# A change to a kernel

A Trainium2 kernel in raw Bass. Each change is traced through the code before it is run; then its result is given, and at the end why.

## The inputs

From the reference program:

~~~python
kernel_name = 'mk_sandwich_d1_jaxref_r4_a0256f'
_drawn_inputs = setup_inputs
def setup_inputs(seed: int=0):
    np.random.seed(seed)
    _w = jnp.asarray
    def _L0_attn_setup():
        import jax, jax.numpy as jnp
        import numpy as np
        B, T, HID = (16, 128, 256)
        NH, NKV, D = (8, 4, 128)
        THETA = 10000.0
        def _rotate_half(x):
            x1, x2 = (x[..., :x.shape[-1] // 2], x[..., x.shape[-1] // 2:])
            return jnp.concatenate((-x2, x1), axis=-1)
        key = jax.random.key(seed)
        k0, k1, k2, k3, k4 = jax.random.split(key, 5)
        s = 0.02
        return {'hidden_states': jax.random.normal(k0, (B, T, HID), dtype=jnp.float32), 'Wq': s * jax.random.normal(k1, (HID, NH * D), dtype=jnp.float32), 'Wk': s * jax.random.normal(k2, (HID, NKV * D), dtype=jnp.float32), 'Wv': s * jax.random.normal(k3, (HID, NKV * D), dtype=jnp.float32), 'Wo': s * jax.random.normal(k4, (NH * D, HID), dtype=jnp.float32)}
    _L0_attn_in = _L0_attn_setup()
    def _L0_ffn_setup():
        import jax, jax.numpy as jnp
        import numpy as np
        N_EXPERTS = 8
        TOP_K = 2
        D_MODEL = 256
        HIDDEN = 1024
        ROUTED_H = 256
        BATCH, SEQ = (2, 1024)
        key = jax.random.key(seed)
        ks = jax.random.split(key, 8)
        std = 0.02
        return {'x': jax.random.normal(ks[0], (BATCH, SEQ, D_MODEL), dtype=jnp.float32), 'w12': std * jax.random.normal(ks[1], (N_EXPERTS, 2 * ROUTED_H, D_MODEL), dtype=jnp.float32), 'w3': std * jax.random.normal(ks[2], (N_EXPERTS, D_MODEL, ROUTED_H), dtype=jnp.float32), 'shared_w1': std * jax.random.normal(ks[3], (HIDDEN, D_MODEL), dtype=jnp.float32), 'shared_w2': std * jax.random.normal(ks[4], (HIDDEN, D_MODEL), dtype=jnp.float32), 'shared_w3': std * jax.random.normal(ks[5], (D_MODEL, HIDDEN), dtype=jnp.float32), 'router_w': std * jax.random.normal(ks[6], (N_EXPERTS, D_MODEL), dtype=jnp.float32), 'expert_bias': jnp.zeros((N_EXPERTS,), dtype=jnp.float32)}
    _L0_ffn_in = _L0_ffn_setup()
    _d = {'L0_attn_hidden_states': _L0_attn_in['hidden_states'], 'L0_attn_Wq': _L0_attn_in['Wq'], 'L0_attn_Wk': _L0_attn_in['Wk'], 'L0_attn_Wv': _L0_attn_in['Wv'], 'L0_attn_Wo': _L0_attn_in['Wo'], 'L0_ffn_w12': _L0_ffn_in['w12'], 'L0_ffn_w3': _L0_ffn_in['w3'], 'L0_ffn_shared_w1': _L0_ffn_in['shared_w1'], 'L0_ffn_shared_w2': _L0_ffn_in['shared_w2'], 'L0_ffn_shared_w3': _L0_ffn_in['shared_w3'], 'L0_ffn_router_w': _L0_ffn_in['router_w'], 'L0_ffn_expert_bias': _L0_ffn_in['expert_bias']}
    _x0 = _d['L0_attn_hidden_states']
    _d['L0_attn_hidden_states'] = jax.random.normal(jax.random.fold_in(jax.random.key(seed), 1), (16, 512, 256), dtype=_x0.dtype)
    del _x0
    return _d
def setup_inputs(seed=0):
    import zlib
    import numpy as np
    out = dict(_drawn_inputs(seed))
    spreads = {'L0_ffn_expert_bias': (0.0, 0.1)}
    factors = {}
    for name, (base, spread) in spreads.items():
        noise = np.random.default_rng([zlib.crc32(name.encode()), seed]).standard_normal(out[name].shape)
        drawn = base * np.exp(spread * noise) if base else spread * noise
        out[name] = jnp.asarray(drawn.astype(out[name].dtype))
    for name, factor in factors.items():
        out[name] = (out[name] * factor).astype(out[name].dtype)
    return out
~~~

## The kernel

This version passes the check below. Parts that the changes do not touch are left out, as marked.

~~~python
from contextlib import ExitStack
import numpy as np
import concourse.bass as bass
from concourse import mybir
F32 = mybir.dt.float32
F32R = mybir.dt.float32r
BF16 = mybir.dt.bfloat16
ALU = mybir.AluOpType
ACT = mybir.ActivationFunctionType
AX_X = mybir.AxisListType.X
P = 128
B, T, C = 16, 512, 256
NH, NKV, D = 8, 4, 128
KC = C // P
NT = T // P
NP = NH // 2
# ... lines 17 to 21 left out
BLOCKS = B
# ... lines 23 to 37 left out
NU = len(UNITS)
RING_START = 5
RING_PER_BATCH = 22
RING_ROPE = (0, 7, 10, 15)
# ... lines 42 to 51 left out
def attention_phase(nc, x, wq, wk, wv, wo, router_wT, rope_tables, masks, x1, xn2, xs, logits):
    with ExitStack() as ctx:
# ... lines 54 to 59 left out
        wq_s = sb("wq_split", [P, 2, KC, NH * D], F32R)
        wk_s = sb("wk_split", [P, 2, KC, NKV * D], F32R)
        wv_s = sb("wv_split", [P, 2, KC, NKV * D], F32R)
        wo_s = sb("wo_split", [P, 2, NH, C], F32R)
        wq_in = sb("wq_in", [P, KC, NH * D])
        wkv_in = sb("wkv_in", [P, 2, KC, NKV * D])
# ... lines 66 to 81 left out
        x2_mv = sb("x2_mv", [P, NT, 2])
        x2_rstd = sb("x2_rstd", [P, NT])
        x2_vare = sb("x2_vare", [P, NT])
        xnT = sb("xnT", [P, 2, KC, T], F32R)
        stats = sb("stats", [P, NT, 6])
        mv = sb("mv", [P, NT, 2])
        rstd = sb("rstd", [P, NT])
        vare = sb("vare", [P, NT])
# ... lines 90 to 97 left out
        v_s = sb("v_split", [P, 2, NT, NKV * D], F32R)
# ... lines 99 to 120 left out
        ln_mv = sem("ln_mv")
        ln_vare = sem("ln_vare")
        ln_rstd = sem("ln_rstd")
# ... lines 124 to 134 left out
        x2_mvs = sem("x2_mvs")
        x2_ve = sem("x2_ve")
        x2_rs = sem("x2_rs")
# ... lines 138 to 168 left out
        def ring_unit(b, offset):
            return ring_base(b) + offset, ring[(RING_START + offset) % 2]
        block = ctx.enter_context(nc.Block())
        @block.sync
        def _(sp):
# ... lines 174 to 184 left out
            def work(b, first, last):
# ... lines 186 to 188 left out
                if not first:
# ... lines 190 to 192 left out
                if not first:
# ... lines 194 to 204 left out
        def _(pe):
            def transpose_xn(b_next, unit0, bank_of):
                pe.wait_ge(xn_ready, b_next + 1)
                for k in range(KC):
                    wait_if_any(pe, ring_free, unit0 + k - 1)
# ... lines 210 to 212 left out
            def project_pair(j, p, unit, bank):
                wait_if_any(pe, ring_free, unit - 1)
                w, head = (wk_s, p) if j == 0 else (wq_s, 2 * p + j - 1)
                n = 0
                for a, c in PASSES:
                    for k in range(KC):
                        mm = pe.matmul(bank[:], w[:, a, k, head * D:(head + 1) * D], xnT[:, c, k, :],
# ... lines 220 to 222 left out
            def project_v(i, unit, bank):
                pe.wait_ge(ring_free, unit - 1)
                n = 0
                for a, c in PASSES:
                    for k in range(KC):
                        mm = pe.matmul(bank[:], xnT[:, a, k, i * P:(i + 1) * P], wv_s[:, c, k, :],
# ... lines 229 to 231 left out
            def scores(b, p, u):
                g = b * (NP * NU) + p * NU + u
                pair = b * NP + p
                pe.wait_ge(kq_lo, pair * 3 + (3 if any(h for h, _, _ in UNITS[u]) else 2))
                wait_if_any(pe, exp_ready, g - 1)
                bank = s_ps[(p * NU + u) % 2]
                for h, i, c0 in UNITS[u]:
                    keys = (i + 1) * P
                    for n, (a, c) in enumerate(PASSES):
                        pe.matmul(bank[:, c0:c0 + keys], kq[:, p % 2, 1 + h, a, i * P:(i + 1) * P],
                                  kq[:, p % 2, 0, c, 0:keys], start=(n == 0), stop=False)
                    mm = pe.matmul(bank[:, c0 + i * P:c0 + keys], ident_bf[:], causal_bf[:], start=False, stop=True)
                mm.then_inc(scores_ready, 1)
            def transposes(b, p, u):
                g = b * (NP * NU) + p * NU + u
                pe.wait_ge(probs_ready, g + 1)
                wait_if_any(pe, pT_lo, g)
                for h, i, c0 in UNITS[u]:
                    for j in range(i + 1):
                        c = c0 + j * P
                        mm = pe.transpose(t_ps[:, c:c + P], probs[:, u, c:c + P], ident)
                mm.then_inc(pT_full, 1)
            def values(b, p, h):
                n = b * NH + 2 * p + h
                pair = b * NP + p
                pe.wait_ge(pT_lo, (pair + 1) * NU)
                if p == 0:
                    pe.wait_ge(ring_free, ring_base(b) + RING_V + NT)
                wait_if_any(pe, oT_lo, n)
                for j in range(NT):
                    for m, (a, c) in enumerate(PASSES):
                        mm = pe.matmul(o_ps[:, j * P:T], v_s[:, a, j, p * D:(p + 1) * D], pT[:, c, h, j, j * P:T],
                                       start=(j == 0 and m == 0), stop=(j == NT - 1 and m == 2))
                mm.then_inc(o_full, 1)
            def out_projection(b, p, h):
                n = b * NH + 2 * p + h
                pe.wait_ge(oT_lo, n + 1)
                if p == 0 and h == 0:
                    wait_if_any(pe, yn_ready, b)
                for i in range(NT):
                    for m, (a, c) in enumerate(PASSES):
                        mm = pe.matmul(y_ps[i // 2][:, (i % 2) * C:(i % 2 + 1) * C],
                                       oT[:, a, h, i * P:(i + 1) * P], wo_s[:, c, 2 * p + h, :],
                                       start=(p == 0 and h == 0 and m == 0 and i % 2 == 0),
                                       stop=(p == NP - 1 and h == 1 and m == 2), skip_group_check=True)
                mm.then_inc(y_full, 1)
            def transpose_xn2(b, unit0, bank0):
                pe.wait_ge(xn2_ready, b + 1)
                for k in range(KC):
                    pe.wait_ge(ring_free, unit0 + k - 1)
                    for i in range(NT):
                        mm = pe.transpose(ring[(bank0 + k) % 2][:, i * P:(i + 1) * P], xn2_sb[:, i, k * P:(k + 1) * P],
                                          ident)
                    mm.then_inc(ring_full, 1)
            def route(unit0, bank0):
                for n in range(2):
                    pe.wait_ge(ring_free, unit0 + 2)
                    for i in range(2 * n, 2 * n + 2):
                        for k in range(KC):
                            mm = pe.matmul(ring[(bank0 + n) % 2][:, (i % 2) * NE:(i % 2 + 1) * NE],
                                           xn2T[:, k, i * P:(i + 1) * P], router_w[:, k, :],
                                           start=(k == 0), stop=(k == KC - 1))
                    mm.then_inc(ring_full, 1)
            def work(b, first, last):
                router = RING_ROUTER_LAST if last else RING_ROUTER
                for p in range(NP):
                    more = not (last and p == NP - 1)
                    before = not (first and p == 0)
                    pb, pp = (b, p - 1) if p else (b - 1, NP - 1)
                    def project(j):
                        if more:
                            if j == 0 and p == NP - 1:
                                pe.wait_ge(ring_free, ring_base(b) + RING_XT + KC)
                            project_pair(j, (p + 1) % NP, *ring_unit(b, RING_ROPE[p] + j))
                    def project_values(i):
                        if p == 0:
                            project_v(i, *ring_unit(b, RING_V + i))
                    scores(b, p, 0)
                    if before:
                        transposes(pb, pp, 3)
                    project(0)
                    scores(b, p, 1)
                    if before:
                        transposes(pb, pp, 4)
                    project(1)
# ... lines 317 to 325 stand in the diff
                    project_values(0)
                    if p == 3 and not first:
                        transpose_xn2(b - 1, ring_base(b) + router, RING_START + router)
                    if before:
                        out_projection(pb, pp, 0)
                    project_values(1)
                    scores(b, p, 4)
                    transposes(b, p, 2)
                    project_values(2)
                    if p == 2 and not last:
                        transpose_xn(b + 1, ring_unit(b, RING_XT)[0], lambda k: ring_unit(0, RING_XT + k)[1])
                    if before:
                        out_projection(pb, pp, 1)
                    project_values(3)
                    if p == 3 and not first:
                        route(ring_base(b) + router, RING_START + router)
            pe.wait_ge(consts_loaded, 48)
            transpose_xn(0, 0, lambda k: ring[k % 2])
            pe.wait_ge(masks_ready, 2)
            pe.wait_ge(w_lo, 2)
            pe.wait_ge(ring_free, KC)
            for j in range(3):
                project_pair(j, 0, KC + j, ring[(KC + j) % 2])
            pe.wait_ge(w_lo, 4)
            batches(pe, work)
            for u in (3, 4):
                transposes(B - 1, NP - 1, u)
            for h in range(2):
                values(B - 1, NP - 1, h)
            for h in range(2):
                out_projection(B - 1, NP - 1, h)
            end = ring_base(B - 1) + RING_ROUTER_END
            transpose_xn2(B - 1, end, RING_START + RING_ROUTER_END)
            route(end, RING_START + RING_ROUTER_END)
        @block.scalar
        def _(act):
            def high_part(out, in_):
                return act.activation(out, in_, ACT.Copy)
            def exponentials(b, p, u):
                g = b * (NP * NU) + p * NU + u
                act.wait_ge(max_ready, g + 1)
                for n, (h, i, c0) in enumerate(UNITS[u]):
                    keys = (i + 1) * P
                    ex = act.activation(probs[:, u, c0:c0 + keys], s_ps[(p * NU + u) % 2][:, c0:c0 + keys], ACT.Exp,
                                        bias=neg_max[:, u, n:n + 1], accum_out=row_sum[:, u, n:n + 1])
                ex.then_inc(exp_ready, 1)
            def normalise(b, p, u):
                g = b * (NP * NU) + p * NU + u
                act.wait_ge(inv_ready, g + 1)
                for n, (h, i, c0) in enumerate(UNITS[u]):
                    keys = (i + 1) * P
                    nm = act.activation(probs[:, u, c0:c0 + keys], probs[:, u, c0:c0 + keys], ACT.Copy,
                                        scale=row_inv[:, u, n:n + 1])
                nm.then_inc(probs_ready, 1)
            def pT_high(b, p, u):
                g = b * (NP * NU) + p * NU + u
                act.wait_ge(pT_full, g + 1)
                if u == 0:
                    wait_if_any(act, o_full, (b * NP + p) * 2)
                for h, i, c0 in UNITS[u]:
                    hi = high_part(pT[:, HI, h, 0:i + 1, i * P:(i + 1) * P],
                                   t_ps[:, c0:c0 + (i + 1) * P].rearrange("p (j t) -> p j t", t=P))
                hi.then_inc(pT_hi, 1)
            def oT_high(b, p, h):
                n = b * NH + 2 * p + h
                act.wait_ge(o_full, n + 1)
                wait_if_any(act, y_full, n - 1)
                high_part(oT[:, HI, h, :], o_ps[:]).then_inc(oT_hi, 1)
            def kq_high(pair, parity, j):
                act.wait_ge(rope_sum, pair * 3 + j + 1)
                high_part(kq[:, parity, j, HI, :], roped[:, (parity * 3 + j) % 2, :]).then_inc(kq_hi, 1)
            def v_high(b, i):
                act.wait_ge(ring_full, ring_base(b) + RING_V + i + 1)
                if i == 0:
                    wait_if_any(act, o_full, b * NH)
                high_part(v_s[:, HI, i, :], ring[(RING_START + RING_V + i) % 2][:]).then_inc(v_hi, 1)
            def xT_high(b_next, unit, k, bank):
                act.wait_ge(ring_full, unit + 1)
                high_part(xnT[:, HI, k, :], bank[:]).then_inc(xT_hi, 1)
            def work(b, first, last):
                for p in range(NP):
                    more = not (last and p == NP - 1)
                    before = not (first and p == 0)
                    pb, pp = (b, p - 1) if p else (b - 1, NP - 1)
                    def kq_next(j):
                        if more:
                            kq_high(b * NP + p + 1, (p + 1) % 2, j)
                    def v_next(i):
                        if p == 0:
                            v_high(b, i)
                    if before:
                        pT_high(pb, pp, 3)
                    exponentials(b, p, 0)
                    if before:
                        pT_high(pb, pp, 4)
                    exponentials(b, p, 1)
                    normalise(b, p, 0)
                    kq_next(0)
                    if before:
# ... lines 425 to 433 stand in the diff
                    exponentials(b, p, 3)
                    normalise(b, p, 3)
                    v_next(0)
                    v_next(1)
                    pT_high(b, p, 2)
                    exponentials(b, p, 4)
                    v_next(2)
                    if p == 2 and not last:
                        for k in range(KC):
                            xT_high(b + 1, ring_unit(b, RING_XT + k)[0], k, ring[(RING_START + RING_XT + k) % 2])
                    kq_next(2)
                    v_next(3)
                    normalise(b, p, 4)
            for k in range(KC):
                xT_high(0, k, k, ring[k % 2])
            act.wait_ge(w_loaded[0], 16)
            high_part(wk_s[:, HI], wkv_in[:, 0]).then_inc(w_hi, 1)
            act.wait_ge(w_loaded[1], 16)
            high_part(wq_s[:, HI], wq_in[:]).then_inc(w_hi, 1)
            act.wait_ge(w_loaded[2], 16)
            high_part(wv_s[:, HI], wkv_in[:, 1]).then_inc(w_hi, 1)
            act.wait_ge(w_loaded[3], 16)
            high_part(wo_s[:, HI], wo_in[:]).then_inc(w_hi, 1)
            for j in range(3):
                kq_high(0, 0, j)
            batches(act, work)
            for u in (3, 4):
                pT_high(B - 1, NP - 1, u)
            for h in range(2):
                oT_high(B - 1, NP - 1, h)
        @block.vector
        def _(dve):
            def low_part(out, in_, high):
                return dve.tensor_tensor(out, in_, high.bitcast(F32), ALU.subtract)
            def row_max(b, p, u):
                g = b * (NP * NU) + p * NU + u
                dve.wait_ge(scores_ready, g + 1)
                for n, (h, i, c0) in enumerate(UNITS[u]):
                    mx = dve.tensor_reduce(neg_max[:, u, n:n + 1], s_ps[(p * NU + u) % 2][:, c0:c0 + (i + 1) * P],
                                           AX_X, ALU.max, negate=True)
                mx.then_inc(max_ready, 1)
            def inverse(b, p, u):
                g = b * (NP * NU) + p * NU + u
                n = len(UNITS[u])
                dve.wait_ge(exp_ready, g + 1)
                dve.reciprocal(row_inv[:, u, 0:n], row_sum[:, u, 0:n]).then_inc(inv_ready, 1)
            def pT_low(b, p, u):
                g = b * (NP * NU) + p * NU + u
                dve.wait_ge(pT_hi, g + 1)
                for h, i, c0 in UNITS[u]:
                    cols = slice(i * P, (i + 1) * P)
                    lo = low_part(pT[:, LO, h, 0:i + 1, cols],
                                  t_ps[:, c0:c0 + (i + 1) * P].rearrange("p (j t) -> p j t", t=P),
                                  pT[:, HI, h, 0:i + 1, cols])
                lo.then_inc(pT_lo, 1)
            def oT_low(b, p, h):
# ... lines 490 to 506 stand in the diff
            def xT_low(b_next, k, bank):
                dve.wait_ge(xT_hi, b_next * KC + k + 1)
                low_part(xnT[:, LO, k, :], bank[:], xnT[:, HI, k, :]).then_inc(ring_free, 1)
            def ln_statistics(b_next):
                dve.wait_ge(x_loaded, (b_next + 1) * 16)
                for i in range(NT):
                    st = dve.bn_stats(stats[:, i, :], x_in[:, i, :])
                st.then_inc(ln_stats, 1)
                dve.wait_ge(x_loaded, 16)
                dve.wait_ge(ln_stats, b_next + 1)
                for i in range(NT):
                    ag = dve.bn_aggr(mv[:, i, :], stats[:, i, :])
                ag.then_inc(ln_mv, 1)
            def ln_apply(b_next):
                dve.wait_ge(ln_rstd, b_next + 1)
                for i in range(NT):
                    ap = dve.tensor_scalar(xn[:, i, :], x_in[:, i, :], mv[:, i, 0:1], rstd[:, i:i + 1],
                                           ALU.subtract, ALU.mult)
                ap.then_inc(xn_ready, 1)
            def y_of(i):
                return y_ps[i // 2][:, (i % 2) * C:(i % 2 + 1) * C]
            def y_statistics(b):
                dve.wait_ge(y_full, (b + 1) * NH)
                for i in range(NT):
                    st = dve.bn_stats(y_stats[:, i, :], y_of(i))
                st.then_inc(y_st, 1)
                dve.wait_ge(x_loaded, 16)
                dve.wait_ge(y_st, b + 1)
                for i in range(NT):
                    ag = dve.bn_aggr(y_mv[:, i, :], y_stats[:, i, :])
                ag.then_inc(y_mvs, 1)
            def y_apply(b):
                dve.wait_ge(y_rs, b + 1)
                wait_if_any(dve, x1_stored, b * 16)
                for i in range(NT):
                    ap = dve.tensor_scalar(yn[:, i, :], y_of(i), y_mv[:, i, 0:1], y_rstd[:, i:i + 1],
                                           ALU.subtract, ALU.mult)
                ap.then_inc(yn_ready, 1)
            def x2_statistics(b):
                dve.wait_ge(x1_ready, b + 1)
                for i in range(NT):
                    st = dve.bn_stats(x2_stats[:, i, :], yn[:, i, :])
                st.then_inc(x2_st, 1)
                dve.wait_ge(x_loaded, 16)
                dve.wait_ge(x2_st, b + 1)
                for i in range(NT):
                    ag = dve.bn_aggr(x2_mv[:, i, :], x2_stats[:, i, :])
                ag.then_inc(x2_mvs, 1)
            def x2_apply(b):
                dve.wait_ge(x2_rs, b + 1)
                wait_if_any(dve, xn2_stored, b * 16)
                for i in range(NT):
                    ap = dve.tensor_scalar(xn2_sb[:, i, :], yn[:, i, :], x2_mv[:, i, 0:1], x2_rstd[:, i:i + 1],
                                           ALU.subtract, ALU.mult)
                ap.then_inc(xn2_ready, 1)
            def copy_xn2T(unit0, bank0):
                for k in range(KC):
                    dve.wait_ge(ring_full, unit0 + k + 1)
                    dve.tensor_copy(xn2T[:, k, :], ring[(bank0 + k) % 2][:]).then_inc(ring_free, 1)
            def keep_logits(b, unit0, bank0):
                for n in range(2):
                    dve.wait_ge(ring_full, unit0 + n + 3)
                    tile = b * NT + 2 * n
                    to = logits[:, tile:tile + 2, :] if isinstance(b, int) else logits[:, bass.ds(tile, 2), :]
                    dve.tensor_scalar(to, ring[(bank0 + n) % 2][:, 0:2 * NE].rearrange("p (i e) -> p i e", e=NE),
                                      1.0, None, ALU.mult).then_inc(ring_free, 1)
            def work(b, first, last):
                router = RING_ROUTER_LAST if last else RING_ROUTER
                for p in range(NP):
# ... lines 576 to 595 stand in the diff
                        oT_low(pb, pp, 0)
# ... lines 597 to 606 stand in the diff
                        ln_apply(b + 1)
                    if p == 3 and not first:
                        x2_apply(b - 1)
                    inverse(b, p, 3)
                    rotate_next(2)
                    v_next(0)
                    v_next(1)
                    if p == 3 and not first:
                        copy_xn2T(ring_base(b) + router, RING_START + router)
                    row_max(b, p, 4)
                    pT_low(b, p, 2)
                    v_next(2)
                    inverse(b, p, 4)
                    if p == 2 and not last:
                        for k in range(KC):
                            xT_low(b + 1, k, ring[(RING_START + RING_XT + k) % 2])
# ... lines 623 to 632 stand in the diff
            ln_apply(0)
            for k in range(KC):
                xT_low(0, k, ring[k % 2])
            dve.wait_ge(consts_loaded, 48)
            dve.tensor_copy(ident_bf[:], mask_in[:, 0, :]).then_inc(masks_ready, 1)
            dve.tensor_copy(causal_bf[:], mask_in[:, 1, :]).then_inc(masks_ready, 1)
            for n, (split, whole) in enumerate(((wk_s, wkv_in[:, 0]), (wq_s, wq_in[:]), (wv_s, wkv_in[:, 1]),
                                                (wo_s, wo_in[:]))):
                dve.wait_ge(w_hi, n + 1)
                low_part(split[:, LO], whole, split[:, HI]).then_inc(w_lo, 1)
            for j in range(3):
                rotate(0, j, 0, KC + j, ring[(KC + j) % 2])
            batches(dve, work)
            for u in (3, 4):
                pT_low(B - 1, NP - 1, u)
            for h in range(2):
                oT_low(B - 1, NP - 1, h)
            y_statistics(B - 1)
            y_apply(B - 1)
            x2_statistics(B - 1)
            x2_apply(B - 1)
            end = ring_base(B - 1) + RING_ROUTER_END
            copy_xn2T(end, RING_START + RING_ROUTER_END)
            keep_logits(B - 1, end, RING_START + RING_ROUTER_END)
        @block.gpsimd
        def _(pool):
            def inverse_std(count, mv_, vare_, rstd_, mv_ready, vare_ready, rstd_ready):
                pool.wait_ge(mv_ready, count)
                pool.tensor_tensor(vare_[:], mv_[:, :, 1], eps_t[:], ALU.add).then_inc(vare_ready, 1)
                pool.wait_ge(vare_ready, count)
                pool.tensor_tensor(rstd_[:], vare_[:], mhalf_t[:], ALU.pow).then_inc(rstd_ready, 1)
            def add_products(pair, j, parity, unit):
                n = pair * 3 + j
                r = (parity * 3 + j) % 2
                pool.wait_ge(ring_free, unit + 1)
                wait_if_any(pool, kq_lo, n - 1)
                pool.tensor_tensor(roped[:, r, :], rope_c[:, r, :], rope_s[:, r, :], ALU.add).then_inc(rope_sum, 1)
            def kq_low(pair, j, parity):
                r = (parity * 3 + j) % 2
                pool.wait_ge(kq_hi, pair * 3 + j + 1)
                pool.tensor_tensor(kq[:, parity, j, LO, :], roped[:, r, :], kq[:, parity, j, HI, :].bitcast(F32),
                                   ALU.subtract).then_inc(kq_lo, 1)
            def pair_work(pair, parity, unit0):
                for j in range(3):
                    add_products(pair, j, parity, unit0 + j)
                    kq_low(pair, j, parity)
            def add_residual(b):
                pool.wait_ge(yn_ready, b + 1)
                pool.wait_ge(res_loaded, (b + 1) * 16)
                pool.tensor_tensor(yn[:], yn[:], x_res[:], ALU.add).then_inc(x1_ready, 1)
            def work(b, first, last):
                for p in range(NP):
                    if not (last and p == NP - 1):
                        pair_work(b * NP + p + 1, (p + 1) % 2, ring_unit(b, RING_ROPE[p])[0])
                    if p == 0 and not first:
                        inverse_std(b, y_mv, y_vare, y_rstd, y_mvs, y_ve, y_rs)
                    if p == 1 and not first:
                        add_residual(b - 1)
                    if p == 1 and not last:
                        inverse_std(b + 2, mv, vare, rstd, ln_mv, ln_vare, ln_rstd)
                    if p == 2 and not first:
                        inverse_std(b, x2_mv, x2_vare, x2_rstd, x2_mvs, x2_ve, x2_rs)
            pool.memset(filler[:], 0.0).then_inc(filler_ready, 1)
            pool.memset(eps_t[:], EPS)
            pool.memset(mhalf_t[:], -0.5).then_inc(pool_consts, 1)
            pool.wait_ge(pool_consts, 1)
            inverse_std(1, mv, vare, rstd, ln_mv, ln_vare, ln_rstd)
            pair_work(0, 0, KC)
            batches(pool, work)
            inverse_std(B, y_mv, y_vare, y_rstd, y_mvs, y_ve, y_rs)
            add_residual(B - 1)
            inverse_std(B, x2_mv, x2_vare, x2_rstd, x2_mvs, x2_ve, x2_rs)
def shared_ffn(nc, ctx, name, xn2, shared_out, w1_s, w2_s, w3_s, ident, first_block, blocks):
    units = HID // P
    def sb(what, shape, dt=F32):
        return ctx.enter_context(nc.sbuf_tensor(f"{name}_{what}", shape, dt))
    def ps(what):
        return ctx.enter_context(nc.psum_tensor(f"{name}_{what}", [P, T], F32))
    def sem(what):
        return ctx.enter_context(nc.semaphore(f"{name}_{what}"))
    x_in = sb("x_in", [P, NT, C])
    xT = sb("xT", [P, 2, KC, T], F32R)
    gate = sb("gate", [P, 2, T])
    hidden = sb("hidden", [P, 2, T])
    h_s = sb("h_split", [P, 2, 2, T], F32R)
    out = sb("out", [P, NT, C])
    h1_ps = [ps("h1_ps0"), ps("h1_ps1")]
    h2_ps = [ps("h2_ps0"), ps("h2_ps1")]
    x_ps = [ps("x_ps0"), ps("x_ps1")]
    y_ps = [ps("y_ps0"), ps("y_ps1")]
    x_loaded, x_turned, xT_hi, xT_lo = sem("x_loaded"), sem("x_turned"), sem("xT_hi"), sem("xT_lo")
    h1_full, h2_full, gate_ready, hidden_ready = sem("h1_full"), sem("h2_full"), sem("gate_ready"), sem("hidden_ready")
    h_hi, h_lo, y_full, out_ready, stored = sem("h_hi"), sem("h_lo"), sem("y_full"), sem("out_ready"), sem("stored")
    x_rows = xn2.rearrange("b (i p) c -> b p i c", p=P)
    out_rows = shared_out.rearrange("b (i p) c -> b p i c", p=P)
    class work:
        x_psum = x_ps
        output = out
        first_gates = gate
        def load(sp, j):
            wait_if_any(sp, x_turned, j * KC)
            sp.dma_start(x_in[:], rows_of(x_rows, first_block + j)).then_inc(x_loaded, 16)
        def store(sp, j):
            sp.wait_ge(out_ready, (j + 1) * 2)
            sp.dma_start(rows_of(out_rows, first_block + j), out[:]).then_inc(stored, 16)
        def turn(pe, j):
            pe.wait_ge(x_loaded, (j + 1) * 16)
            wait_if_any(pe, xT_lo, j * KC)
            for k in range(KC):
                for i in range(NT):
                    mm = pe.transpose(x_ps[k][:, i * P:(i + 1) * P], x_in[:, i, k * P:(k + 1) * P], ident)
                mm.then_inc(x_turned, 1)
        def tensor(pe, j, last, before_up=lambda m: None, before_down=lambda m: None):
            def up(m):
                before_up(m)
                if m == 0:
                    pe.wait_ge(xT_lo, (j + 1) * KC)
                wait_if_any(pe, hidden_ready, j * units + m - 1)
                for w, bank, full in ((w1_s, h1_ps[m % 2], h1_full), (w2_s, h2_ps[m % 2], h2_full)):
                    n = 0
                    for a, c in PASSES:
                        for k in range(KC):
                            mm = pe.matmul(bank[:], w[:, a, k, m * P:(m + 1) * P], xT[:, c, k, :],
                                           start=(n == 0), stop=(n == 3 * KC - 1))
                            n += 1
                    mm.then_inc(full, 1)
            def down(m):
                before_down(m)
                pe.wait_ge(h_lo, j * units + m + 1)
                if m == 0:
                    wait_if_any(pe, out_ready, j * 2)
                for i in range(NT):
                    for n, (a, c) in enumerate(PASSES):
                        mm = pe.matmul(y_ps[i // 2][:, (i % 2) * C:(i % 2 + 1) * C],
                                       h_s[:, m % 2, a, i * P:(i + 1) * P], w3_s[:, c, m, :],
                                       start=(m == 0 and n == 0 and i % 2 == 0),
                                       stop=(m == units - 1 and n == 2), skip_group_check=True)
                mm.then_inc(y_full, 1)
            for m in range(units):
                up(m)
                if m >= 1:
                    down(m - 1)
            if not last:
                work.turn(pe, j + 1)
            down(units - 1)
# ... lines 778 to 783 left out
        def scalar(act, j, last, between=lambda m: None):
# ... lines 785 to 805 left out
        def vector(dve, j, last, between=lambda m: None):
# ... lines 807 to 824 left out
def peeled(engine, count, slot_work, heads=1):
    for j in range(heads):
        slot_work(j, j == 0, False)
    with engine.Fori(heads, count - 1) as j:
# ... lines 829 to 850 left out
def routing_phase(nc, xn2, xs, logits, expert_bias, lanes, masks, shared_w, expert_w, shared_out,
                  w1_s, w2_s, w3_s, w12_s, we3_s, ident, dest, gates, tile_expert):
    half = BLOCKS // 2
    with ExitStack() as ctx:
# ... lines 855 to 858 left out
        shared = shared_ffn(nc, ctx, "sh0", xn2, shared_out, w1_s, w2_s, w3_s, ident, 0, half)
# ... lines 860 to 863 left out
        prob, value, first, second = (room[:, n] for n in range(4))
# ... lines 865 to 908 left out
        def _(sp):
# ... lines 910 to 924 left out
            peeled(sp, half, work, heads=3)
            shared.all_stored(sp)
            for q in range(2):
                sp.wait_ge(rows_sent[q], half * 16 * NT * TOP_K)
        @block.gpsimd
        def _(pool):
# ... lines 931 to 950 left out
            with pool.Fori(2, half + 1) as nth:
# ... lines 952 to 958 left out
        def _(pe):
# ... lines 960 to 977 left out
            peeled(pe, half, work, heads=3)
        @block.scalar
        def _(act):
# ... lines 981 to 983 left out
            peeled(act, half, lambda j, first_, last: shared.scalar(
                act, j, last, lambda m: split_high(act, to_split(j, m))), heads=3)
        @block.vector
        def _(dve):
# ... lines 988 to 1061 left out
            def work(j, first_, last):
                def between(m):
                    split_low(dve, to_split(j, m))
                    if first_:
# ... lines 1066 to 1071 left out
                        if m == 6:
                            take_best(first)
                        if m == 7:
                            step(dve.scalar_tensor_tensor(value, first, TAKEN, value, ALU.mult, ALU.add))
                            find_best()
                    if isinstance(j, int) and j == 1:
                        if m == 0:
                            take_best(second)
                            dve.tensor_tensor(chosen[:], first, second, ALU.add).then_inc(chosen_ready, 1)
# ... lines 1081 to 1088 left out
                        if m == 6:
                            choose(0, first)
# ... lines 1091 to 1097 left out
            peeled(dve, half, work, heads=3)
# ... lines 1099 to 1276 left out
def combine_phase(nc, xn2, x1, ys, shared_out, w1_s, w2_s, w3_s, ident, dest, gates, out):
    half = BLOCKS // 2
    with ExitStack() as ctx:
# ... lines 1280 to 1283 left out
        shared = shared_ffn(nc, ctx, "sh1", xn2, shared_out, w1_s, w2_s, w3_s, ident, half, half)
# ... lines 1285 to 1290 left out
        mv = sb("c_mv", [P, NT, 2])
        vare = sb("c_vare", [P, NT])
        rstd = sb("c_rstd", [P, NT])
# ... lines 1294 to 1315 left out
        def _(sp):
# ... lines 1317 to 1345 left out
            peeled(sp, half, work)
        @block.gpsimd
        def _(pool):
# ... lines 1349 to 1362 left out
            def invert(c):
                pool.wait_ge(mv_ready, c + 1)
                pool.tensor_tensor(vare[:], mv[:, :, 1], eps_t[:], ALU.add).then_inc(vare_ready, 1)
                pool.wait_ge(vare_ready, c + 1)
                pool.tensor_tensor(rstd[:], vare[:], mhalf_t[:], ALU.pow).then_inc(rstd_ready, 1)
# ... lines 1368 to 1375 left out
            with pool.Fori(2, half + 1) as nth:
# ... lines 1377 to 1380 left out
            for c, q in blocks_of(half - 1):
# ... lines 1382 to 1384 left out
        def _(pe):
            shared.turn(pe, 0)
            peeled(pe, half, lambda j, first_, last: shared.tensor(pe, j, last))
        @block.scalar
        def _(act):
            shared.split_x_high(act, 0)
            peeled(act, half, lambda j, first_, last: shared.scalar(act, j, last))
        @block.vector
        def _(dve):
# ... lines 1394 to 1408 left out
            def moments(c, q):
# ... lines 1410 to 1415 left out
                for i in range(NT):
                    ag = dve.bn_aggr(mv[:, i, :], stats[:, i, :])
                ag.then_inc(mv_ready, 1)
            def normalize(c, q):
                dve.wait_ge(rstd_ready, c + 1)
                for i in range(NT):
                    nm = dve.tensor_scalar(from_shared[:, q, i, :], from_shared[:, q, i, :], mv[:, i, 0:1],
                                           rstd[:, i:i + 1], ALU.subtract, ALU.mult)
# ... lines 1424 to 1445 left out
            peeled(dve, half, work)
# ... lines 1447 to 1489 left out
def rope_constants():
    inv_freq = np.float32(1) / np.float32(THETA) ** (np.arange(0, D, 2, dtype=np.float32) / np.float32(D))
# ... lines 1492 to 1494 left out
    scale = 1 / np.sqrt(D)
# ... lines 1496 to 1525 left out
~~~

## The check

Each version is built for the chip and then run in the instruction-level simulator with its race detector on. The run must end, and the outputs must be finite and agree with the reference within bounds. A version can fail by a data race, a semaphore race, a deadlock, NaN or inf, wrong values, a read of memory that it has not written, or a refusal by the build. The simulator fills memory that was never written with NaN and refuses most reads of bytes that still belong to an earlier tile. The race detector takes semaphore waits and drains, with what follows from them, as order. Queue order serves between TensorE's matmuls and transposes, except in the row-tile case below; on another engine it does not order a compute instruction's write after an earlier compute instruction's read, whatever the distance. It also counts as data races, when nothing orders them, two engines on one PSUM bank and 32-partition quadrant, reads included; two matmuls from different row tiles of one tiling mode into one bank and quadrant; and two Pool instructions in which different Q7 cores both read or both write the same 16 partitions, the cores being counted from each operand's start partition. A wait on an engine's compute instruction covers its earlier compute instructions. Most reads of SBUF or PSUM bytes last written under another tensor's name are refused, padding included.

## Change 1, to the kernel above

~~~diff
--- before.py
+++ after.py
@@ -317,9 +317,9 @@
                     if before:
                         values(pb, pp, 0)
                     scores(b, p, 2)
+                    transposes(b, p, 0)
                     if before:
                         values(pb, pp, 1)
-                    transposes(b, p, 0)
                     scores(b, p, 3)
                     transposes(b, p, 1)
                     project(2)
@@ -425,9 +425,9 @@
                         oT_high(pb, pp, 0)
                     normalise(b, p, 1)
                     exponentials(b, p, 2)
+                    pT_high(b, p, 0)
                     if before:
                         oT_high(pb, pp, 1)
-                    pT_high(b, p, 0)
                     kq_next(1)
                     normalise(b, p, 2)
                     pT_high(b, p, 1)
@@ -490,17 +490,23 @@
                 n = b * NH + 2 * p + h
                 dve.wait_ge(oT_hi, n + 1)
                 low_part(oT[:, LO, h, :], o_ps[:], oT[:, HI, h, :]).then_inc(oT_lo, 1)
-            def rotate(pair, j, parity, unit, bank):
+            def rotate_cos(pair, j, parity, unit, bank):
                 n = pair * 3 + j
                 r = (parity * 3 + j) % 2
                 t = 0 if j == 0 else 2
-                half = D // 2
                 dve.wait_ge(ring_full, unit + 1)
                 wait_if_any(dve, rope_sum, n - 1)
                 dve.tensor_tensor(rope_c[:, r, :], bank[:], tables[:, t, :], ALU.mult)
+            def rotate_sin(pair, j, parity, unit, bank):
+                r = (parity * 3 + j) % 2
+                t = 0 if j == 0 else 2
+                half = D // 2
                 dve.tensor_tensor(rope_s[0:half, r, :], bank[half:D], tables[0:half, t + 1, :], ALU.mult)
                 dve.tensor_tensor(rope_s[half:D, r, :], bank[0:half], tables[half:D, t + 1, :],
                                   ALU.mult).then_inc(ring_free, 1)
+            def rotate(*which):
+                rotate_cos(*which)
+                rotate_sin(*which)
             def v_low(b, i):
                 dve.wait_ge(v_hi, b * NT + i + 1)
                 low_part(v_s[:, LO, i, :], ring[(RING_START + RING_V + i) % 2][:], v_s[:, HI, i, :]).then_inc(ring_free, 1)
@@ -576,20 +582,21 @@
                     more = not (last and p == NP - 1)
                     before = not (first and p == 0)
                     pb, pp = (b, p - 1) if p else (b - 1, NP - 1)
-                    def rotate_next(j):
+                    def rotate_next(j, part=rotate):
                         if more:
-                            rotate(b * NP + p + 1, j, (p + 1) % 2, *ring_unit(b, RING_ROPE[p] + j))
+                            part(b * NP + p + 1, j, (p + 1) % 2, *ring_unit(b, RING_ROPE[p] + j))
                     def v_next(i):
                         if p == 0:
                             v_low(b, i)
                     row_max(b, p, 0)
                     if before:
                         pT_low(pb, pp, 3)
-                    rotate_next(0)
+                    row_max(b, p, 1)
+                    inverse(b, p, 0)
+                    rotate_next(0, rotate_cos)
                     if before:
                         pT_low(pb, pp, 4)
-                    row_max(b, p, 1)
-                    inverse(b, p, 0)
+                    rotate_next(0, rotate_sin)
                     rotate_next(1)
                     inverse(b, p, 1)
                     if before:
@@ -597,10 +604,14 @@
                     row_max(b, p, 2)
                     if p == 1 and not first:
                         y_apply(b - 1)
+                    if p == 2 and not last:
+                        ln_statistics(b + 1)
+                    if p == 3 and not first:
+                        x2_statistics(b - 1)
+                    inverse(b, p, 2)
+                    pT_low(b, p, 0)
                     if before:
                         oT_low(pb, pp, 1)
-                    inverse(b, p, 2)
-                    pT_low(b, p, 0)
                     row_max(b, p, 3)
                     pT_low(b, p, 1)
                     if p == 2 and not last:
@@ -623,10 +634,6 @@
                     v_next(3)
                     if p == 0 and not first:
                         y_statistics(b - 1)
-                    if p == 1 and not last:
-                        ln_statistics(b + 1)
-                    if p == 2 and not first:
-                        x2_statistics(b - 1)
                     if p == 3 and not first:
                         keep_logits(b - 1, ring_base(b) + router, RING_START + router)
             ln_statistics(0)
~~~

### Trace

1. The diff, hunk by hunk.
- PE `work`: `transposes(b, p, 0)` moves ahead of `values(pb, pp, 1)`. Touches `t_ps`, `o_ps`, `probs_ready`, `pT_lo`, `pT_full`, `o_full`.
- ACT `work`: `pT_high(b, p, 0)` moves ahead of `oT_high(pb, pp, 1)`. Touches `pT[:, HI]`, `pT_full`, `o_full`, `pT_hi`, `oT_hi`.
- DVE `rotate` is split into `rotate_cos` (both waits, writes `rope_c`) and `rotate_sin` (writes `rope_s`, increments `ring_free`).
- DVE `work`, head: `row_max(b,p,1)` and `inverse(b,p,0)` move ahead of the first rotation; `pT_low(pb,pp,4)` sits between its cos and sin parts.
- DVE `work`, middle: `ln_statistics(b+1)` is added at p == 2 and `x2_statistics(b-1)` at p == 3; `inverse(b,p,2)` and `pT_low(b,p,0)` move ahead of `oT_low(pb,pp,1)`.
- DVE `work`, end: `ln_statistics` (p == 1) and `x2_statistics` (p == 2) are removed. Semaphores `ln_mv`, `x2_mvs`, `ln_rstd`, `x2_rs`, `x1_ready`.

2. PE order. New sequence: `values(pb,pp,0)`, `scores(b,p,2)`, `transposes(b,p,0)`, `values(pb,pp,1)`. Take b=0, p=1, with NU = 5 (units 0 to 4 are used). `transposes(0,1,0)` has g = 5 and waits `probs_ready >= 6` and `pT_lo >= 5`. `pT_lo` reaches 5 at `pT_low(0,0,4)`, which needs `pT_high(0,0,4)` and `transposes(0,0,4)`, all earlier in their streams. `probs_ready` 6 comes from `normalise(0,1,0)`, after `inverse(0,1,0)`, after `exponentials(0,1,0)`; none waits for `values(0,0,1)`. The overwrite of `t_ps` is covered by `pT_lo >= 5`, since the low part follows the high part through `pT_hi`.

3. Does `values(pb,pp,1)` get released too early or never? It waits `pT_lo >= (pair+1)*NU` = 5 for pair 0 and `oT_lo >= n` = 1. `oT_low(0,0,0)` stands before `row_max(b,p,2)` on DVE and needs `oT_high(0,0,0)`, which precedes `normalise(b,p,1)` on ACT. Both are reachable without `pT_low(0,1,0)`.

4. Can `pT_high(b,p,0)` overwrite `pT` while `values(pb,pp,1)` still reads it? The line `wait_if_any(act, o_full, (b * NP + p) * 2)` for u == 0 demands `o_full >= 2` at b=0, p=1, that is both `values(0,0,0)` and `values(0,0,1)`. PE issues `values(0,0,1)` right after `transposes(0,1,0)`, with waits met in step 3. ACT therefore proceeds, and `oT_high(0,0,1)` follows with `o_full >= 2` and `y_full >= 0`. For a middle trip, b=3, p=2: `oT_high(3,1,1)` has n = 27 and waits `y_full >= 26`, the out projections of (3,0), issued during p=1. The `pT[:, LO]` write inherits the order through `dve.wait_ge(pT_hi, g + 1)`. Closed by that `o_full` wait.

5. DVE head. `row_max(0,1,1)` waits `scores_ready >= 7`. PE reaches `scores(0,1,1)` after `transposes(pb,pp,3)` and `project(0)`. It waits `kq_lo` of pair 1 (made during p=0) and `exp_ready >= 5`. `project(0)` at unit 5+7 = 12 (if `ring_base(0)` is 5; its definition is left out) waits `ring_free >= unit - 1`, from earlier units, and not from the rotation of this unit. So moving `row_max` ahead of the rotation forms no cycle. `inverse(0,1,0)` waits `exp_ready >= 6`; ACT runs `pT_high(0,0,3)` then `exponentials(0,1,0)`, fed by `row_max(0,1,0)`.

6. Split rotation. `rotate_cos` carries `wait_ge(ring_full, unit + 1)` and the `rope_sum >= n - 1` wait; a DVE wait holds back everything after it, so `rotate_sin` starts under both. The increment stays on the last instruction, and a wait on it covers the earlier `rope_c` write and bank read. `pT_low(pb,pp,4)` between them waits `pT_hi`, via `transposes(pb,pp,4)`, which precedes `project(1)` on PE and needs no `ring_free` from this unit. The order of `ring_free` increments on DVE is unchanged: unit j=0, then j=1. Operands are the same access patterns as before, one PSUM input each.

7. DVE middle. `inverse(b,p,2)` waits for `exponentials(b,p,2)`, which needs `row_max(b,p,2)` just before. `pT_low(b,p,0)` needs `pT_high(b,p,0)`, hence `o_full` from step 4. `oT_low(pb,pp,1)` then follows `oT_high(pb,pp,1)`. The three engines agree on the new order.

8. The moved statistics and Pool. Pool's `work` is untouched. At p == 1: `inverse_std(b + 2, mv, vare, rstd, ln_mv, ln_vare, ln_rstd)`, opening with `pool.wait_ge(mv_ready, count)`. For b=0 (first, not last): p=0 runs `pair_work(1, ...)`; p=1 runs `pair_work(2, ...)`, skips `add_residual`, then waits `ln_mv >= 2`. `ln_mv` is 1 after the prologue `ln_statistics(0)`. The increment to 2 is `ag.then_inc(ln_mv, 1)` in `ln_statistics(1)`. That call stood at the end of DVE's p == 1; it now stands in p == 2, after `row_max(b, p, 2)`. Pool does not start `pair_work(3, ...)` of p=2 until DVE gets there. Does DVE need anything from `pair_work(3)` before that point?

9. DVE b=0, p=2, before `ln_statistics(1)`: `row_max(0,2,0)`, `pT_low(0,1,3)`, `row_max(0,2,1)`, `inverse(0,2,0)`, `rotate_cos(3, 0)`, `pT_low(0,1,4)`, `rotate_sin`, `rotate(3, 1)`, `inverse(0,2,1)`, `oT_low(0,1,0)`, `row_max(0,2,2)`.
- `rotate_cos(3,0)`: n = 9, waits `rope_sum >= 8`. Pairs 0, 1, 2 give 9 increments. Met.
- `rotate(3,1)`: n = 10, waits `rope_sum >= 9`. Met by pair 2's last `add_products`. It waits `ring_full` from `project(1)`, whose `ring_free` wait comes from DVE.
- `scores(0,2,u)` waits `kq_lo >= 2*3+3 = 9` at most; pair 2's `kq_low` gives 9.
So DVE's own waits do not name pair 3's Pool work. The ACT-fed ones remain.

10. ACT b=0, p=2: `pT_high(0,1,3)`, `exponentials(0,2,0)`, `pT_high(0,1,4)`, `exponentials(0,2,1)`, `normalise(0,2,0)`, `kq_next(0)`, `oT_high(0,1,0)`. `kq_next(0)` is `kq_high(3, 1, 0)` with `act.wait_ge(rope_sum, pair * 3 + j + 1)` = `rope_sum >= 10`. The count stands at 9; the tenth increment is `add_products(3, 0, ...)` in Pool's p=2. ACT stops there, ahead of `oT_high(0,1,0)`.

11. DVE's `inverse(0,2,1)` passes, as `exponentials(0,2,1)` precedes the stop. Next, under `if before:`, `oT_low(0,1,0)` has n = 2 and waits `oT_hi >= 3`. `oT_hi` holds 2 from `oT_high(0,0,0)` and `oT_high(0,0,1)`; the third is `oT_high(0,1,0)`, behind ACT's stop. The cycle: DVE waits `oT_hi >= 3` from ACT; ACT waits `rope_sum >= 10` from Pool; Pool waits `ln_mv >= 2` from `ln_statistics(1)`, which lies later in DVE's stream than `oT_low(0,1,0)`. Each wait blocks its engine's stream, so no timing breaks it.

12. `x2_statistics(b-1)` has the same shape: Pool at p == 2 waits `x2_mvs >= b`, now incremented in DVE's p == 3 after `oT_low(b,2,0)`, which needs `oT_high(b,2,0)`, behind ACT's `kq_high`, which waits for `rope_sum` from Pool's p == 3. It would first bite at b=1 and is not reached. The SP lines that wait around `x_in` are left out.

13. Weighing. Steps 2 to 7 close on printed waits, and no unordered access appears in b=0, p=0 to p=2. The cycle of step 11 is certain on every schedule and is met at b=0, p=2. The run is expected to hang with Pool on `ln_mv`, ACT on `rope_sum` and DVE on `oT_hi`.

Verdict before the run: it deadlocks (chance of passing: 2 in 100).

### Result

The version deadlocked.

~~~text
DeadlockException: Deadlock detected!
simulate(): machine quiescent with 39 timeline(s) still parked — deadlock:
  core 0 I-2494: parked on SemWait { wait: SyncWait { sync_type: semaphore, id: 135, ant_name: Some("rope_sum"), wait_mode: sem_ge_imm, wait_value: Some(10), wait_reg: None }, receive_overhead_ns: 8 }
  core 0 I-3359: parked on SemWait { wait: SyncWait { sync_type: semaphore, id: 147, ant_name: Some("oT_hi"), wait_mode: sem_ge_imm, wait_value: Some(3), wait_reg: None }, receive_overhead_ns: 7 }
  core 0 I-4290: parked on SemWait { wait: SyncWait { sync_type: semaphore, id: 113, ant_name: Some("ln_mv"), wait_mode: sem_ge_imm, wait_value: Some(2), wait_reg: None }, receive_overhead_ns: 35 }
[cut]
~~~

## Trying a fix

Step 11 found this cycle: ACT's `rope_sum` 10, DVE's `oT_hi` 3 and Pool's `ln_mv` 2 are the three printed waits; the rest is cut. Step 12 names its `x2_mvs` twin. Pool must invert between products 1 and 2, because `rotate_next(2)` follows both applies.

~~~diff
--- before.py
+++ after.py
@@ -680,6 +680,8 @@
                 pool.tensor_tensor(kq[:, parity, j, LO, :], roped[:, r, :], kq[:, parity, j, HI, :].bitcast(F32),
                                    ALU.subtract).then_inc(kq_lo, 1)
-            def pair_work(pair, parity, unit0):
+            def pair_work(pair, parity, unit0, before_last=lambda: None):
                 for j in range(3):
+                    if j == 2:
+                        before_last()
                     add_products(pair, j, parity, unit0 + j)
                     kq_low(pair, j, parity)
@@ -690,14 +692,17 @@
             def work(b, first, last):
                 for p in range(NP):
+                    def invert_moments():
+                        if p == 2 and not last:
+                            inverse_std(b + 2, mv, vare, rstd, ln_mv, ln_vare, ln_rstd)
+                        if p == 3 and not first:
+                            inverse_std(b, x2_mv, x2_vare, x2_rstd, x2_mvs, x2_ve, x2_rs)
                     if not (last and p == NP - 1):
-                        pair_work(b * NP + p + 1, (p + 1) % 2, ring_unit(b, RING_ROPE[p])[0])
+                        pair_work(b * NP + p + 1, (p + 1) % 2, ring_unit(b, RING_ROPE[p])[0], invert_moments)
+                    else:
+                        invert_moments()
                     if p == 0 and not first:
                         inverse_std(b, y_mv, y_vare, y_rstd, y_mvs, y_ve, y_rs)
                     if p == 1 and not first:
                         add_residual(b - 1)
-                    if p == 1 and not last:
-                        inverse_std(b + 2, mv, vare, rstd, ln_mv, ln_vare, ln_rstd)
-                    if p == 2 and not first:
-                        inverse_std(b, x2_mv, x2_vare, x2_rstd, x2_mvs, x2_ve, x2_rs)
             pool.memset(filler[:], 0.0).then_inc(filler_ready, 1)
             pool.memset(eps_t[:], EPS)
~~~

Products 0 and 1 need only rotations ahead of the moved statistics, and ACT can issue `kq_next(1)` without anything DVE does after them. Pool then releases `ln_apply` or `x2_apply`, and `rotate_next(2)` follows. Counts stay the same, and the last batch, with no products at p == 3, still inverts. The left-out SP order and `batches` are the remaining risk, likely small because both applies keep their places. Chance of passing: 88 in 100.

The patched version passed the check.

The run confirms the cure under the simulator's check; the patched version was not run on a chip. It keeps the moved statistics. "Pool must invert between products 1 and 2" is too narrow: by the printed order an inversion after product 0 would do as well, since ACT passes `kq_next(0)` then. Outside the last batch, whose p == 3 has no products, both inversions now also queue behind product 1 and its `kq_low`. Neither moved inversion was tested alone.

## Why change 1 failed

The deciding rule comes from the code: a `wait_ge` holds back the rest of its engine's stream. Before the change `ln_statistics(1)` ended DVE's p == 1 at b=0 and needed nothing that Pool produces after its wait. Raw Bass emits these waits as written, so by the code a chip would hang too (not run); the Trainium skill, Debugging Trainium Hangs, lists unsatisfiable semaphore waits as a cause of hangs.

The trace in hindsight. Steps 8, 10 and 11 decided it and hold. Step 5 rested on the left-out definition of `ring_base`, step 2 took NU = 5 from the unit indices used, and step 12 noted the left-out SP waits on `x_in`. The second cycle of step 12 was not run by itself; the patched version does not have it, as that wait now follows products 0 and 1 at p == 3, and the last batch has no products there. The patched version keeps the changed PE, ACT and DVE orders, which settles the conclusions of steps 2 to 7 for the simulator's check.

To carry over. When a semaphore's increment moves later in one engine's stream in raw Bass, find the unchanged wait on the consumer engine, list what that engine produces after the wait, and test whether the producer needs any of it, through a third engine too, before reaching the new position.
